# A change to a kernel

A Trainium2 kernel in raw Bass. Each change is traced through the code before it is run; then its result is given, and at the end why.

## The inputs

From the reference program:

~~~python
kernel_name = 'mk_adj_ffn_d1_adj_r2_55b7b3'
_drawn_inputs = setup_inputs
def setup_inputs(seed: int=0):
    np.random.seed(seed)
    _w = jnp.asarray
    def _rec_inputs():
        import jax
        import jax.numpy as jnp
        _gk = jax.random.key(seed)
        x = 7.22e-05 + 1 * jax.random.normal(jax.random.fold_in(_gk, 1), (1354, 512), jnp.float32)
        _a = jax.random.bernoulli(jax.random.fold_in(_gk, 2), 0.0014771, (1354, 1354))
        _a = jnp.logical_or(_a, jnp.swapaxes(_a, -1, -2))
        _a = jnp.logical_or(_a, jnp.eye(1354, dtype=bool))
        adj = _a.astype(jnp.int32)
        return (x, adj)
    x, adj = _rec_inputs()
    def _L0_gnn_setup():
        import jax, jax.numpy as jnp
        import numpy as np
        N = 4096
        F_IN = 512
        F_OUT = 512
        ALPHA = 0.2
        NEG_INF = -9000000000000000.0
        key = jax.random.key(seed)
        k0, k1, k2, k3, k4 = jax.random.split(key, 5)
        input = jax.random.normal(k0, (N, F_IN), dtype=jnp.float32)
        W = jax.random.normal(k1, (F_IN, F_OUT), dtype=jnp.float32) * np.sqrt(2.0 / (F_IN + F_OUT)).astype(np.float32)
        a1 = jax.random.normal(k2, (F_OUT, 1), dtype=jnp.float32) * 0.05
        a2 = jax.random.normal(k3, (F_OUT, 1), dtype=jnp.float32) * 0.05
        adj = jax.random.randint(k4, (N, N), 0, 2, dtype=jnp.int32)
        return {'input': input, 'adj': adj, 'W': W, 'a1': a1, 'a2': a2}
    _L0_gnn_all = _L0_gnn_setup()
    _L0_gnn_in = {k: v for k, v in _L0_gnn_all.items() if k in ('W', 'a1', 'a2')}
    del _L0_gnn_all
    def _L0_ffn_setup():
        import jax, jax.numpy as jnp
        import numpy as np
        key = jax.random.key(seed)
        ks = jax.random.split(key, 5)
        B, T, D, E = (4, 1024, 512, 8)
        inputs = jax.random.normal(ks[0], (B, T, D), dtype=jnp.float32)
        Wr = jax.random.normal(ks[1], (D, E), dtype=jnp.float32) * 0.02
        br = jnp.zeros((E,), dtype=jnp.float32)
        W1 = jax.random.normal(ks[2], (E, D, D), dtype=jnp.float32) * 0.02
        b1 = jnp.zeros((E, D), dtype=jnp.float32)
        W2 = jax.random.normal(ks[3], (E, D, D), dtype=jnp.float32) * 0.02
        b2 = jnp.zeros((E, D), dtype=jnp.float32)
        return {'inputs': inputs, 'Wr': Wr, 'br': br, 'W1': W1, 'b1': b1, 'W2': W2, 'b2': b2}
    _L0_ffn_all = _L0_ffn_setup()
    _L0_ffn_in = {k: v for k, v in _L0_ffn_all.items() if k in ('Wr', 'br', 'W1', 'b1', 'W2', 'b2')}
    del _L0_ffn_all
    return {'x': x, 'adj': adj, 'L0_gnn_W': _L0_gnn_in['W'], 'L0_gnn_a1': _L0_gnn_in['a1'], 'L0_gnn_a2': _L0_gnn_in['a2'], 'L0_ffn_Wr': _L0_ffn_in['Wr'], 'L0_ffn_br': _L0_ffn_in['br'], 'L0_ffn_W1': _L0_ffn_in['W1'], 'L0_ffn_b1': _L0_ffn_in['b1'], 'L0_ffn_W2': _L0_ffn_in['W2'], 'L0_ffn_b2': _L0_ffn_in['b2']}
def setup_inputs(seed=0):
    import zlib
    import numpy as np
    out = dict(_drawn_inputs(seed))
    spreads = {'L0_ffn_br': (0.0, 0.517), 'L0_ffn_b1': (0.0, 0.8), 'L0_ffn_b2': (0.0, 0.41)}
    factors = {'L0_ffn_Wr': 2.811, 'L0_ffn_W1': 8.0, 'L0_ffn_W2': 5.857}
    for name, (base, spread) in spreads.items():
        noise = np.random.default_rng([zlib.crc32(name.encode()), seed]).standard_normal(out[name].shape)
        drawn = base * np.exp(spread * noise) if base else spread * noise
        out[name] = jnp.asarray(drawn.astype(out[name].dtype))
    for name, factor in factors.items():
        out[name] = (out[name] * factor).astype(out[name].dtype)
    return out
~~~

## The kernel

This version passes the check below. Parts that the changes do not touch are left out, as marked.

~~~python
from contextlib import ExitStack
import concourse.bass as bass
from concourse import mybir
ALU = mybir.AluOpType
ACT = mybir.ActivationFunctionType
AX = mybir.AxisListType
F32 = mybir.dt.float32
F32R = mybir.dt.float32r
BF16 = mybir.dt.bfloat16
I32 = mybir.dt.int32
U32 = mybir.dt.uint32
P = 128
# ... lines 13 to 16 left out
def gat_moe(nc, x, adj, W, a1, a2, Wr, br, W1, b1, W2, b2, out):
    N, D = x.shape
    E = Wr.shape[1]
    KC = D // P
    NT = (N + P - 1) // P
    TAIL = N - (NT - 1) * P
    CAP = N // E - 1
# ... lines 24 to 30 stand in the diff
    BANKS3 = (0, 4, 8, NT)
    assert D == 512 and E == 8 and P < CAP <= 2 * P and CAP == 2 * HALF and NT == 11 and TAIL < P
    x1_d = nc.dram_tensor("x1_rows", [N, ROW], F32).ap()
    def rows(t):
        return TAIL if isinstance(t, int) and t == NT - 1 else P
    def there(t, n=NT):
        return not isinstance(t, int) or 0 <= t < n
    with ExitStack() as ctx:
        def sb(name, shape, dt=F32):
            return ctx.enter_context(nc.sbuf_tensor(name, shape, dt))
        def sem(name):
            return ctx.enter_context(nc.semaphore(name))
        x_all = sb("x_all", [P, NT, ROW])
        h_hi = sb("h_hi", [P, NT, D], F32R)
        h_lo = sb("h_lo", [P, NT, D], F32R)
        w_raw = sb("w_raw", [P, KC, WC])
        w_hi = sb("w_hi", [P, KC, WC], F32R)
        w_lo = sb("w_lo", [P, KC, WC], F32R)
# ... lines 49 to 51 left out
        adj_s = sb("adj_s", [P, 3, N], I32)
        wide = sb("wide", [P, 2, N])
        score2, f2b = wide[:, 0, :], wide[:, 1, :]
        prob = sb("prob", [P, 2, N])
# ... lines 56 to 58 left out
        w1_s, w2_s = w12[:, 0:2, :, :], w12[:, 2:4, :, :]
        xn = w12[:, :, :, :].rearrange("p i c n -> p (i c) n")[:, 0:NT, :]
        ident = sb("ident", [P, P])
        upto = sb("upto", [P, P], BF16)
        ones = sb("ones", [P, P], BF16)
        vecs = sb("vecs", [P, 4, D])
        a_b, wa2_b = (vecs[:, 0, :], vecs[:, 1, :]), vecs[:, 2, :]
        wr_s = sb("wr_s", [P, KC, E])
        br_b = sb("br_b", [P, E])
        b_cols = sb("b_cols", [P, 2, E * KC])
        half = sb("half", [P, 1])
        rev_e = sb("rev_e", [P, E])
        token1 = sb("token1", [P, NT])
        place1 = sb("place1", [P, CAP])
# ... lines 73 to 87 left out
        logit = sb("logit", [P, NT, E])
        lmax = sb("lmax", [P, NT])
        below = sb("below", [P, NT, E])
        first = sb("first", [P, NT, E])
        firstm = sb("firstm", [P, NT])
        expl = sb("expl", [P, NT, E])
# ... lines 94 to 109 stand in the diff
        gx_t = [prob[:, i, 0:KC * CAP].rearrange("p (c n) -> p c n", c=KC) for i in range(2)]
        hid = [adj_s[:, i, 0:KC * CAP].bitcast(F32).rearrange("p (c n) -> p c n", c=KC) for i in range(2)]
        eo_t = [adj_s[:, i, KC * CAP:2 * KC * CAP].bitcast(F32).rearrange("p (c n) -> p c n", c=KC)
# ... lines 113 to 118 stand in the diff
        banks = [ctx.enter_context(nc.psum_tensor(f"bank{i}", [P, 512], F32)) for i in range(8)]
        xt_ps = (banks[0], banks[1])
        h_ps = ((banks[2], banks[3]), (banks[4], banks[5]))
        row_ps, b_ps = (banks[6], banks[7], banks[1]), banks[0]
# ... lines 123 to 129 stand in the diff
        s_w = [sem(f"s_w{c}") for c in range(KC)]
        s_a = [sem("s_a1"), sem("s_a2")]
        s_small, s_bias = sem("s_small"), sem("s_bias")
        s_adj = [sem(f"s_adj{i}") for i in range(3)]
        s_w1 = [sem("s_w1_0"), sem("s_w1_1")]
# ... lines 135 to 143 left out
        s_row, s_f2b, s_bt, s_bc = (sem(n) for n in ("s_row", "s_f2b", "s_bt", "s_bc"))
        s_pen, s_fmax, s_zmax, s_rmax, s_off = (
            sem(n) for n in ("s_pen", "s_fmax", "s_zmax", "s_rmax", "s_off"))
        s_low, s_arg, s_prob, s_rinv = (sem(n) for n in ("s_low", "s_arg", "s_prob", "s_rinv"))
        s_pt = [sem(f"s_pt{b}") for b in range(3)]
# ... lines 149 to 167 stand in the diff
            return (t - par) * (each // 2) + each
        def after(eng, sem_, t, lag):
            if not isinstance(t, int) or t >= lag:
                eng.wait_ge(sem_, t - (lag - 1))
# ... lines 172 to 179 left out
        def sweep(eng, step, lag, ahead, n, first=2, start=None):
# ... lines 181 to 189 left out
        @block.sync
# ... lines 191 to 197 stand in the diff
                sp.dma_start(a_b[i], a.rearrange("n o -> (n o)").partition_broadcast(P)).then_inc(s_a[i], 16)
            sp.wait_ge(s_w[0], 16)
            for t in range(2, NT):
                load_x(t)
            sp.dma_start(wr_s[:, :, :], Wr.rearrange("(c p) e -> p c e", p=P)).then_inc(s_small, 16)
            sp.dma_start(br_b[:, :], br.partition_broadcast(P)).then_inc(s_small, 16)
            def load_adj(t):
                R = rows(t)
                if t >= 3:
                    sp.wait_ge(s_prob, t - 2)
                sp.dma_start(adj_s[0:R, t % 3, :], adj[t * P:t * P + R, :]).then_inc(s_adj[t % 3], 16)
# ... lines 209 to 219 stand in the diff
                sp.dma_start(w1_s[:, par, :, :], v1.rearrange("(c p) n -> p c n", p=P)).then_inc(s_w1[par], 16)
            def load_w2(e, par):
                v2 = W2[e, :, :] if isinstance(e, int) else W2[bass.ds(e, 1), :, :].rearrange("a k n -> (a k) n")
                after_halves(sp, s_eo, e, 2)
                sp.dma_start(w2_s[:, par, :, :], v2.rearrange("(c p) n -> p c n", p=P)).then_inc(s_w2[par], 16)
# ... lines 225 to 245 left out
        def _(pool):
# ... lines 247 to 288 left out
            def residual(t):
                R = rows(t)
                pool.wait_ge(s_relu, t + 1)
                pool.tensor_tensor(x_all[0:R, t, 0:D], x_all[0:R, t, 0:D], relu_s[0:R, :], ALU.add).then_inc(s_x1, 1)
            def power2(t):
# ... lines 294 to 304 stand in the diff
                                            bass.IndirectOffsetOnAxis(ap=src[0:HALF, j, e:e + 1], axis=0)
                                            ).then_inc(s_x1g[e], 16)
            def scatter_out(e):
                for j in range(2):
                    pool.wait_ge(s_fin, e * 2 + j + 1)
# ... lines 310 to 321 stand in the diff
                if e < E:
                    pool.wait_ge(s_gt, e - 1)
                    gather_x1(e)
            for e in range(E - 2, E):
# ... lines 326 to 331 stand in the diff
            act.activation(lmax[:, 0:1], half[:, :], ACT.Identity)
            def normal(t):
                R = rows(t)
                act.wait_ge(s_x[t], 16)
# ... lines 336 to 348 left out
            def h_high(t):
                R, par = rows(t), t % 2
                act.wait_ge(s_h, t + 1)
                for j in range(2):
                    ins = act.activation(h_hi[0:R, t, j * H0:(j + 1) * H0], h_ps[par][j][0:R, 0:H0], ACT.Copy)
                ins.then_inc(s_hhi, 1)
# ... lines 355 to 443 left out
            def exps(t):
                R, par = rows(t), t % 2
                act.wait_ge(s_arg, t + 1)
                after(act, s_pt[2], t, 2)
                after(act, s_rinv, t, 2)
                act.activation(prob[0:R, par, :], arg[t % 3][0:R, :], ACT.Exp,
                               accum_out=rsum[0:R, par, :]).then_inc(s_prob, 1)
            def x2_copy(t, par):
                R = rows(t)
                act.wait_ge(s_x2t, t + 1)
                v = x2_ps[:, :].rearrange("p (c n) -> p c n", c=KC)
                act.activation(x2t[:, par, :, 0:R], v[:, :, 0:R], ACT.Copy).then_inc(s_x2, 1)
            def exp_below(b):
                t0, t1 = BATCH[b]
                act.wait_ge(s_below, b + 1)
                act.activation(expl[:, t0:t1, :], below[:, t0:t1, :], ACT.Exp).then_inc(s_expl, 1)
            low_slope(0)
            x_high(10)
            h_high(8)
            exps(0)
            h_high(9)
# ... lines 465 to 479 stand in the diff
                par = t % 2
# ... lines 481 to 484 left out
                if t + 2 < NT:
                    exps(t + 2)
                p_high(t + 1, 1 - par, 1)
# ... lines 488 to 503 stand in the diff
                ins.then_inc(s_gxt, 1)
# ... lines 505 to 512 left out
            def eo_bias_low(e, par):
                act.wait_ge(s_eo, e * 2 + 1)
                after_halves(act, s_y, e, 2)
                for c in range(KC // 2):
                    ins = act.activation(eo_t[par][:, c, :], eo_ps[0][:, c * CAP:(c + 1) * CAP],
                                         ACT.Identity, bias=b_cols[:, 1, bass.ds(e * KC + c, 1)])
                ins.then_inc(s_eol, 1)
            act.wait_ge(s_bc, 1)
            def expert(e, par):
# ... lines 522 to 536 stand in the diff
                dve.wait_ge(s_stat, t + 1)
# ... lines 538 to 603 left out
            def penalty(t):
                R = rows(t)
                adj_in(dve, t)
                dve.tensor_scalar(arg[t % 3][0:R, :], adj_s[0:R, t % 3, :], 0.0, MASKED,
                                  ALU.is_le, ALU.mult).then_inc(s_pen, 1)
# ... lines 609 to 631 left out
            def sum_inverse(t, par):
                R = rows(t)
                dve.wait_ge(s_prob, t + 1)
                after(dve, s_relu, t, 2)
                dve.reciprocal(rinv[0:R, par, :], rsum[0:R, par, :]).then_inc(s_rinv, 1)
            def p_low(t, par, b):
                R = rows(t)
                dve.wait_ge(s_phi[b], t + 1)
                k0, k1 = BANKS3[b], BANKS3[b + 1]
                v = (pt_ps if t else pt0_ps)[b][:, 0:(k1 - k0) * P].rearrange("p (k n) -> p k n", n=P)
                if b < 2:
                    dve.tensor_tensor(pt_lo[:, par, k0:k1, 0:R], v[:, :, 0:R],
                                      pt_hi[:, par, k0:k1, 0:R].bitcast(F32), ALU.subtract).then_inc(s_plo[b], 1)
                else:
                    dve.tensor_tensor(pt_lo[:, par, k0:k1 - 1, 0:R], v[:, 0:k1 - k0 - 1, 0:R],
                                      pt_hi[:, par, k0:k1 - 1, 0:R].bitcast(F32), ALU.subtract)
                    dve.tensor_tensor(pt_lo[0:TAIL, par, k1 - 1, 0:R], v[0:TAIL, k1 - k0 - 1, 0:R],
                                      pt_hi[0:TAIL, par, k1 - 1, 0:R].bitcast(F32), ALU.subtract
                                      ).then_inc(s_plo[b], 1)
# ... lines 651 to 654 left out
            def stats2(t, par):
                R = rows(t)
                dve.wait_ge(s_x1, t + 1)
                dve.bn_stats(stat2[0:R, :], x_all[0:R, t, 0:D]).then_inc(s_stat2, 1)
            def variance2(t, par):
                R = rows(t)
                hold(dve, s_stat2, t + 1)
# ... lines 662 to 677 stand in the diff
                by_e = [P, n, E]
                dve.wait_ge(s_lg, t1)
                dve.tensor_reduce(lmax[:, t0:t1], logit[:, t0:t1, :], AX.X, ALU.max).then_inc(s_lmax, 1)
# ... lines 681 to 688 left out
                dve.tensor_reduce(firstm[:, t0:t1], first[:, t0:t1, :], AX.X, ALU.max).then_inc(s_firstm, 1)
                dve.wait_ge(s_firstm, b + 1)
# ... lines 691 to 738 stand in the diff
            scores(0)
# ... lines 740 to 748 left out
            p_low(0, 0, 0)
            p_low(0, 0, 1)
# ... lines 751 to 764 stand in the diff
            dve.wait_ge(s_const, 8)
            dve.wait_ge(s_small, 32)
            for t in range(1, NT - 1):
# ... lines 768 to 777 left out
                    scores(t + 3)
# ... lines 779 to 812 stand in the diff
                                  ALU.mult).then_inc(s_scale, 1)
                dve.wait_ge(s_scale, e + 1)
                for j in range(2):
                    dve.tensor_scalar(xg[0:HALF, par, j, :], x1_g[e][0:HALF, j, 0:D], x1_g[e][0:HALF, j, D:D + 1],
                                      scale_s[0:HALF, par, j:j + 1], ALU.subtract, ALU.mult).then_inc(s_xg, 1)
            def eo_bias_high(e):
# ... lines 819 to 821 left out
                for c in range(KC // 2, KC):
                    ins = dve.tensor_scalar(eo_t[e % 2][:, c, :], eo_ps[1][:, (c % 2) * CAP:(c % 2 + 1) * CAP],
# ... lines 824 to 829 stand in the diff
                    v = x1_g[e][0:HALF, j, 0:D]
# ... lines 831 to 837 stand in the diff
                if e >= 1:
# ... lines 839 to 842 left out
        def _(pe):
# ... lines 844 to 852 stand in the diff
                if t == 0:
# ... lines 854 to 866 left out
            def h_raw(t, j):
                c0, c1 = ((0, H0), (H0, WC))[j]
# ... lines 869 to 933 left out
            def attend(t, par, b):
# ... lines 935 to 945 left out
                if b == 2:
# ... lines 947 to 961 stand in the diff
                                    start=(c == 0), stop=(c == KC - 1))
                ins.then_inc(s_logit, 1)
            def positions(b):
# ... lines 965 to 979 stand in the diff
                                    start=False, stop=(s == t1 - 2))
                ins.then_inc(s_post, 1)
            def dispatch(b):
# ... lines 983 to 999 stand in the diff
# ... lines 1000 to 1020 left out
            for j in range(2):
                ins = pe.transpose(b_ps[:, j * E * KC:(j + 1) * E * KC], b_rows[:, j, :],
# ... lines 1023 to 1057 stand in the diff
                for c in range(KC):
                    o = (c % 2) * CAP
                    for j in range(2):
# ... lines 1061 to 1068 stand in the diff
                    if f % 2 == 1:
                        ins.then_inc(done, 1)
            def first_layer(e, par):
# ... lines 1072 to 1078 stand in the diff
                after(pe, s_eol, e, 1)
                after(pe, s_eov, e, 1)
                layer(eo_ps, w2_s[:, par, :, :], hid[par], s_eo)
            def out_turn(e, par):
                after_halves(pe, s_fin, e, 1)
                for half_, done in ((0, s_eol), (1, s_eov)):
                    pe.wait_ge(done, e + 1)
                    for j in range(2):
                        for c in range(half_ * KC // 2, (half_ + 1) * KC // 2):
                            ins = pe.transpose(y_ps[j][0:HALF, c * P:(c + 1) * P],
                                               eo_t[par][:, c, j * HALF:(j + 1) * HALF],
                                               ident[:, :])
                        if half_:
                            ins.then_inc(s_y, 1)
# ... lines 1093 to 1108 stand in the diff
def kernel(**inputs):
# ... lines 1110 to 1124 left out
~~~

## The check

Each version is built for the chip and then run in the instruction-level simulator with its race detector on. The run must end, and the outputs must be finite and agree with the reference within bounds. A version can fail by a data race, a semaphore race, a deadlock, NaN or inf, wrong values, a read of memory that it has not written, or a refusal by the build. The simulator fills memory that was never written with NaN and refuses most reads of bytes that still belong to an earlier tile.

## Change 1, to the kernel above

~~~diff
--- before.py
+++ after.py
@@ -24,7 +24,8 @@
     HALF = CAP // 2
     ROW = D + 2
     NOWHERE = 5000
-    BATCH = ((0, 8), (8, NT))
+    BATCH = ((0, 8), (8, NT - 1), (NT - 1, NT))
+    EARLY = 8
     FCOL = 6
     H0 = D // 2
     WC = D + 2
@@ -94,16 +95,22 @@
         zsum = sb("zsum", [P, NT])
         gate = sb("gate", [P, NT])
         onehot = sb("onehot", [P, NT, E], BF16)
-        what = sb("what", [P, NT, E, 2])
-        posm = sb("posm", [P, NT, E])
+        what = sb("what", [P, NT, E, 3], F32R)
+        gparts = sb("gparts", [P, NT, 2], F32R)
+        posm = first
         pos = sb("pos", [P, NT])
         relu_s = w_raw[:, 0, 0:D]
-        xn2 = w_raw[:, 2:4, 0:D]
+        xn2 = (w_raw[:, 2, 0:D], w_raw[:, 3, 0:D], adj_s[:, 0, 0:D].bitcast(F32))
+        xg0 = adj_s[:, 2, 0:2 * D].bitcast(F32).rearrange("p (j n) -> p j n", j=2)
         b_rows = w_raw[0:E * KC, 1, 0:2 * P].rearrange("q (j p) -> q j p", j=2)
         dot = prob[:, 1, 0:2 * D].rearrange("p (i n) -> p i n", i=2)
         junks = [v[:, i * D:(i + 1) * D] for v in (prob[:, 0, :], prob[:, 1, :], score2, f2b) for i in range(2)]
         arg = [adj_s[:, i, :].bitcast(F32) for i in range(3)]
-        slot_is = prob[:, :, :].rearrange("p i n -> p (i n)")[:, 0:NT * CAP].rearrange("p (t n) -> p t n", t=NT)
+        slot_is = [v[:, :, :].rearrange("p c n -> p (c n)")[:, o:o + (t1 - t0) * CAP].rearrange(
+            "p (t n) -> p t n", n=CAP) for v, o, (t0, t1) in ((w_hi, 0, BATCH[0]), (w_lo, 0, BATCH[1]),
+                                                              (w_lo, 2 * CAP, BATCH[2]))]
+        place_e0 = wide[:, :, :].rearrange("p i n -> p (i n)")[:, 2 * ROW:2 * ROW + (NT - EARLY) * CAP].rearrange(
+            "p (t n) -> p t n", n=CAP)
         x1_g = [v[:, :, :].rearrange("p t n -> p (t n)")[:, i * 2 * ROW:(i + 1) * 2 * ROW].rearrange(
             "p (j n) -> p j n", j=2) for v, n in ((wide, 2), (vecs, 1), (x_all, E - 3)) for i in range(n)]
         xg = w_raw[:, :, 0:D].rearrange("p (i j) n -> p i j n", i=2)
@@ -113,6 +120,9 @@
                 for i in range(2)]
         gate_s = sb("gate_s", [P, 2, E])
         scale_s = sb("scale_s", [P, 2, 2])
+        src0 = sb("src0", [P, 2], U32)
+        sums = below[:, 0:6, :].rearrange("p t e -> p (t e)").rearrange("p (j e k) -> p j e k", j=2, k=3)
+        gate0 = sb("gate0", [P, 2])
         emp = sb("emp", [P, 2, E])
         dest = sb("dest", [P, 2, E], U32)
         src = sb("src", [P, 2, E], U32)
@@ -123,7 +133,7 @@
         pt_ps, pt0_ps = (banks[1], banks[2], banks[3]), (banks[6], banks[7], banks[1])
         o_ps = (banks[4], banks[5])
         x2_ps, logit_ps = banks[6], banks[7]
-        pos_ps, slots_ps = (banks[0], banks[3]), (banks[1], banks[2])
+        pos_ps, slots_ps, gx0_ps = (banks[0], banks[3], banks[3]), banks[1], (banks[0], banks[5])
         gx_ps, hid_ps, eo_ps, y_ps = ((banks[0], banks[1]), (banks[2], banks[3]),
                                       (banks[4], banks[5]), (banks[6], banks[7]))
         s_x = [sem(f"s_xin{t}") for t in range(NT)]
@@ -149,19 +159,22 @@
         s_phi = [sem(f"s_phi{b}") for b in range(3)]
         s_plo = [sem(f"s_plo{b}") for b in range(3)]
         s_o, s_relu, s_x1 = sem("s_o"), sem("s_relu"), sem("s_x1")
-        s_out = [sem("s_out0"), sem("s_out1")]
+        s_out, s_rows = sem("s_out"), [sem("s_rows0"), sem("s_rows1")]
         s_stat2, s_mv2, s_ve2, s_rstd2, s_xn2 = (
             sem(n) for n in ("s_stat2", "s_mv2", "s_ve2", "s_rstd2", "s_xn2"))
         s_x2t, s_x2, s_logit = sem("s_x2t"), sem("s_x2"), sem("s_logit")
         s_lg, s_lmax, s_below, s_first, s_firstm, s_onehot = (
             sem(n) for n in ("s_lg", "s_lmax", "s_below", "s_first", "s_firstm", "s_onehot"))
-        s_expl, s_zsum, s_gate, s_what = (sem(n) for n in ("s_expl", "s_zsum", "s_gate", "s_what"))
+        s_expl, s_zsum, s_gate, s_ghi, s_glo, s_what = (
+            sem(n) for n in ("s_expl", "s_zsum", "s_gate", "s_ghi", "s_glo", "s_what"))
         s_post, s_posm, s_pos, s_slot, s_slots = (
             sem(n) for n in ("s_post", "s_posm", "s_pos", "s_slot", "s_slots"))
         s_src, s_gates, s_emp, s_dest, s_scale, s_xg = (
             sem(n) for n in ("s_src", "s_gates", "s_emp", "s_dest", "s_scale", "s_xg"))
         s_gt, s_gxt, s_hidv, s_eol, s_eov = (sem(n) for n in ("s_gt", "s_gxt", "s_hidv", "s_eol", "s_eov"))
         s_hid, s_eo, s_y, s_fin = (sem(n) for n in ("s_hid", "s_eo", "s_y", "s_fin"))
+        s_wrm, s_wrc, s_src0, s_gate0, s_e0, s_gx0, s_sums = (
+            sem(n) for n in ("s_wrm", "s_wrc", "s_src0", "s_gate0", "s_e0", "s_gx0", "s_sums"))
         s_x1g = [sem(f"s_x1g{e}") for e in range(E)]
         s_end = [sem("s_end0"), sem("s_end1")]
         def landed(t, par, each=16):
@@ -191,7 +204,8 @@
         def _(sp):
             def load_x(t):
                 R = rows(t)
-                sp.dma_start(x_all[0:R, t, 0:D], x[t * P:t * P + R, :]).then_inc(s_x[t], 16)
+                w = D if t else H0
+                sp.dma_start(x_all[0:R, t, 0:w], x[t * P:t * P + R, 0:w]).then_inc(s_x[t], 16)
             load_x(0)
             load_x(1)
             for a, i in ((a1, 0), (a2, 1)):
@@ -209,11 +223,11 @@
             def store_out(t):
                 R = rows(t)
                 sp.wait_ge(s_x1, t + 1)
-                sp.dma_start(out[t * P:t * P + R, :], x_all[0:R, t, 0:D]).then_inc(s_out[t % 2], 16)
+                sp.dma_start(out[t * P:t * P + R, :], x_all[0:R, t, 0:D]).then_inc(s_out, 16)
             def store_x1(t):
                 R = rows(t)
                 sp.wait_ge(s_rstd2, t + 1)
-                sp.dma_start(x1_d[t * P:t * P + R, :], x_all[0:R, t, :]).then_inc(s_out[t % 2], 16)
+                sp.dma_start(x1_d[t * P:t * P + R, :], x_all[0:R, t, :]).then_inc(s_rows[t // EARLY], 16)
             def load_w1(e, par):
                 v1 = W1[e, :, :] if isinstance(e, int) else W1[bass.ds(e, 1), :, :].rearrange("a k n -> (a k) n")
                 after_halves(sp, s_hid, e, 2)
@@ -294,11 +308,24 @@
                 R = rows(t)
                 pool.wait_ge(s_ve2, t + 1)
                 pool.tensor_tensor(x_all[0:R, t, D + 1:D + 2], ve2[0:R, :], half[0:R, :], ALU.pow).then_inc(s_rstd2, 1)
+            def gather_early():
+                pool.wait_ge(s_rows[0], 16 * EARLY)
+                pool.wait_ge(s_src0, 1)
+                for j in range(2):
+                    pool.indirect_dma_start(x1_g[0][0:HALF, j, :], None, x1_d[0:EARLY * P, :],
+                                            bass.IndirectOffsetOnAxis(ap=src0[0:HALF, j:j + 1], axis=0)
+                                            ).then_inc(s_x1g[0], 16)
             pool.wait_ge(s_const, 8)
             for t in range(NT):
                 if t < NT - 1:
                     residual(t)
+                if t == NT - 2:
+                    gather_early()
                 power2(t)
+            R = rows(NT - 1)
+            pool.wait_ge(s_rstd2, NT)
+            pool.tensor_scalar(xn2[NT - 1 - EARLY][0:R, :], x_all[0:R, NT - 1, 0:D], x_all[0:R, NT - 1, D:D + 1],
+                               x_all[0:R, NT - 1, D + 1:D + 2], ALU.subtract, ALU.mult).then_inc(s_xn2, 1)
             def gather_x1(e):
                 for j in range(2):
                     pool.indirect_dma_start(x1_g[e][0:HALF, j, :], None, x1_d,
@@ -310,12 +337,13 @@
                     pool.indirect_dma_start(out, bass.IndirectOffsetOnAxis(ap=dest[0:HALF, j, e:e + 1], axis=0),
                                             x1_g[e][0:HALF, j, 0:D], None, bounds_check=N - 1, oob_is_err=False
                                             ).then_inc(s_end[e % 2], 16)
-            pool.wait_ge(s_out[0], landed(10, 0, 32))
-            pool.wait_ge(s_out[1], landed(9, 1, 32))
-            pool.wait_ge(s_src, 2)
+            pool.wait_ge(s_out, 16 * NT)
+            pool.wait_ge(s_rows[1], 16 * (NT - EARLY))
+            pool.wait_ge(s_src, 1)
+            gather_x1(1)
+            pool.wait_ge(s_xg, 2)
             gather_x1(0)
-            gather_x1(1)
-            pool.wait_ge(s_dest, 2)
+            pool.wait_ge(s_dest, 1)
             for e in range(2, E + 2):
                 if e >= 4:
                     scatter_out(e - 4)
@@ -326,6 +354,7 @@
                 scatter_out(e)
         @block.scalar
         def _(act):
+            act.dma_start(x_all[:, 0, H0:D], x[0:P, H0:D]).then_inc(s_x[0], 16)
             for c in range(KC):
                 act.dma_start(w_raw[:, c, 0:D], W[c * P:(c + 1) * P, :]).then_inc(s_w[c], 16)
             act.wait_ge(s_const, 1)
@@ -465,15 +494,15 @@
             for b in range(3):
                 p_high(0, 0, b)
             low_slope(1)
+            h_high(10)
             exps(1)
-            h_high(10)
             act.wait_ge(s_bt, 1)
             act.activation(b_cols[:, :, :], b_ps[:, 0:2 * E * KC].rearrange("p (j n) -> p j n", j=2),
                            ACT.Copy).then_inc(s_bc, 1)
             low_slope(2)
             p_high(1, 1, 0)
+            exps(2)
             p_high(1, 1, 1)
-            exps(2)
             p_high(1, 1, 2)
             low_slope(3)
             for t in range(1, NT - 1):
@@ -488,16 +517,21 @@
                 if t + 3 < NT:
                     low_slope(t + 3)
                 p_high(t + 1, 1 - par, 2)
+            exp_below(0)
+            x2_copy(NT - 3, 0)
             relu_out(NT - 2, 1)
-            x2_copy(NT - 3, 0)
-            exp_below(0)
             x2_copy(NT - 2, 1)
+            exp_below(1)
             relu_out(NT - 1, 0)
             x2_copy(NT - 1, 0)
-            exp_below(1)
+            exp_below(2)
             def gx_copy(e, par):
                 act.wait_ge(s_gt, e + 1)
                 after_halves(act, s_hid, e, 2)
+                if isinstance(e, int) and e == 0:
+                    act.activation(gx_t[0][:, 0:2, :], gx0_ps[0][:, 0:2 * CAP].rearrange("p (c n) -> p c n", c=2),
+                                   ACT.Copy).then_inc(s_gxt, 1)
+                    return
                 for j in range(2):
                     ins = act.activation(gx_t[par][:, 2 * j:2 * j + 2, :],
                                          gx_ps[j][:, 0:2 * CAP].rearrange("p (c n) -> p c n", c=2), ACT.Copy)
@@ -522,15 +556,17 @@
                 if there(e, E):
                     hid_relu(e, par)
                 if there(e + 1, E):
+                    if isinstance(e, int) and e == 0:
+                        eo_bias_low(e, par)
                     gx_copy(e + 1, 1 - par)
-                if there(e, E):
+                if there(e, E) and not (isinstance(e, int) and e == 0):
                     eo_bias_low(e, par)
             sweep(act, expert, 0, 1, E)
         @block.vector
         def _(dve):
             def spread(t):
                 R = rows(t)
-                dve.wait_ge(s_x[t], 16)
+                dve.wait_ge(s_x[t], 16 if t else 32)
                 dve.bn_stats(stat[0:R, t, :], x_all[0:R, t, 0:D]).then_inc(s_stat, 1)
             def moments(t):
                 R = rows(t)
@@ -662,16 +698,21 @@
                 dve.bn_aggr(x_all[0:R, t, D:D + 2], stat2[0:R, :]).then_inc(s_mv2, 1)
                 dve.wait_ge(s_mv2, t + 1)
                 dve.tensor_scalar(ve2[0:R, :], x_all[0:R, t, D + 1:D + 2], EPS, None, ALU.add).then_inc(s_ve2, 1)
-            def normal2(t, par):
+            def normal2(t):
                 R = rows(t)
                 dve.wait_ge(s_rstd2, t + 1)
-                after(dve, s_x2t, t, 2)
-                dve.tensor_scalar(xn2[0:R, par, :], x_all[0:R, t, 0:D], x_all[0:R, t, D:D + 1],
+                dve.tensor_scalar(xn2[t - EARLY][0:R, :], x_all[0:R, t, 0:D], x_all[0:R, t, D:D + 1],
                                   x_all[0:R, t, D + 1:D + 2], ALU.subtract, ALU.mult).then_inc(s_xn2, 1)
             def biased(t):
                 R = rows(t)
                 dve.wait_ge(s_logit, t + 1)
-                dve.tensor_tensor(logit[0:R, t, :], logit_ps[0:R, 0:E], br_b[0:R, :], ALU.add).then_inc(s_lg, 1)
+                dve.wait_ge(s_rstd2, t + 1)
+                dve.scalar_tensor_tensor(logit[0:R, t, :], logit_ps[0:R, 0:E], x_all[0:R, t, D + 1:D + 2], br_b[0:R, :],
+                                         ALU.mult, ALU.add).then_inc(s_lg, 1)
+            def wr_center():
+                dve.wait_ge(s_wrm, 1)
+                dve.scalar_tensor_tensor(wr_s[:, :, :], logit_ps[:, 0:E].unsqueeze(1).broadcast_to([P, KC, E]), 2.0 / D,
+                                         wr_s[:, :, :], ALU.mult, ALU.add).then_inc(s_wrc, 1)
             def choose(b):
                 t0, t1 = BATCH[b]
                 n = t1 - t0
@@ -691,48 +732,85 @@
                 dve.tensor_tensor(onehot[:, t0:t1, :], rev_e[:, :].unsqueeze(1).broadcast_to(by_e),
                                   firstm[:, t0:t1].unsqueeze(2).broadcast_to(by_e), ALU.is_equal
                                   ).then_inc(s_onehot, 1)
+            def gates(b):
+                t0, t1 = BATCH[b]
+                dve.wait_ge(s_expl, b + 1)
+                dve.tensor_reduce(zsum[:, t0:t1], expl[:, t0:t1, :], AX.X, ALU.add).then_inc(s_zsum, 1)
+                dve.wait_ge(s_zsum, b + 1)
+                dve.reciprocal(gate[:, t0:t1], zsum[:, t0:t1]).then_inc(s_gate, 1)
             def token_and_gate(b):
                 t0, t1 = BATCH[b]
-                by_e = [P, t1 - t0, E]
-                dve.wait_ge(s_expl, b + 1)
-                dve.tensor_reduce(zsum[:, t0:t1], expl[:, t0:t1, :], AX.X, ALU.add).then_inc(s_zsum, 1)
+                n = t1 - t0
+                by_e = [P, n, E]
                 dve.wait_ge(s_onehot, b + 1)
                 dve.tensor_tensor(what[:, t0:t1, :, 0], onehot[:, t0:t1, :],
                                   token1[:, t0:t1].unsqueeze(2).broadcast_to(by_e), ALU.mult)
-                dve.wait_ge(s_zsum, b + 1)
-                dve.reciprocal(gate[:, t0:t1], zsum[:, t0:t1]).then_inc(s_gate, 1)
                 dve.wait_ge(s_gate, b + 1)
-                dve.tensor_tensor(what[:, t0:t1, :, 1], onehot[:, t0:t1, :],
-                                  gate[:, t0:t1].unsqueeze(2).broadcast_to(by_e), ALU.mult).then_inc(s_what, 1)
-            def places(b):
+                dve.tensor_copy(gparts[:, t0:t1, 0], gate[:, t0:t1]).then_inc(s_ghi, 1)
+                dve.wait_ge(s_ghi, b + 1)
+                dve.tensor_tensor(gparts[:, t0:t1, 1], gate[:, t0:t1], gparts[:, t0:t1, 0].bitcast(F32),
+                                  ALU.subtract).then_inc(s_glo, 1)
+                dve.wait_ge(s_glo, b + 1)
+                for k in range(2):
+                    ins = dve.tensor_tensor(what[:, t0:t1, :, 1 + k], onehot[:, t0:t1, :],
+                                            gparts[:, t0:t1, k].bitcast(F32).unsqueeze(2).broadcast_to(by_e), ALU.mult)
+                ins.then_inc(s_what, 1)
+            def ranks(b):
                 t0, t1 = BATCH[b]
                 n = t1 - t0
                 dve.wait_ge(s_post, b + 1)
                 dve.tensor_tensor(posm[:, t0:t1, :], pos_ps[b][:, 0:n * E].rearrange("p (t e) -> p t e", t=n),
                                   onehot[:, t0:t1, :], ALU.mult).then_inc(s_posm, 1)
+            def places(b):
+                t0, t1 = BATCH[b]
+                n = t1 - t0
                 dve.wait_ge(s_posm, b + 1)
                 dve.tensor_reduce(pos[:, t0:t1], posm[:, t0:t1, :], AX.X, ALU.add).then_inc(s_pos, 1)
-                dve.wait_ge(s_pt[2], NT)
                 dve.wait_ge(s_pos, b + 1)
-                dve.tensor_tensor(slot_is[:, t0:t1, :], place1[:, :].unsqueeze(1).broadcast_to([P, n, CAP]),
+                dve.tensor_tensor(slot_is[b][:, :, :], place1[:, :].unsqueeze(1).broadcast_to([P, n, CAP]),
                                   pos[:, t0:t1].unsqueeze(2).broadcast_to([P, n, CAP]), ALU.is_equal
                                   ).then_inc(s_slot, 1)
+            def places_first(b, t):
+                dve.wait_ge(s_posm, b + 1)
+                dve.wait_ge(s_gate, b + 1)
+                dve.tensor_scalar(place_e0[:, t - EARLY, :], place1[:, :], posm[:, t, 0:1], gate[:, t:t + 1],
+                                  ALU.is_equal, ALU.mult).then_inc(s_e0, 1)
+            slot_sums = slots_ps[0:HALF, 0:2 * E * 3].rearrange("p (j e k) -> p j e k", j=2, k=3)
+            def sources_early():
+                dve.wait_ge(s_slots, 1)
+                dve.tensor_copy(sums[0:HALF, :, :, :], slot_sums).then_inc(s_sums, 1)
+                dve.wait_ge(s_sums, 1)
+                dve.tensor_scalar(src0[0:HALF, :], sums[0:HALF, :, 0, 0], 1.0, -1.0, ALU.max, ALU.add).then_inc(s_src0, 1)
+                dve.tensor_tensor(gate0[0:HALF, :], sums[0:HALF, :, 0, 1], sums[0:HALF, :, 0, 2], ALU.add
+                                  ).then_inc(s_gate0, 1)
             def sources():
-                token = [slots_ps[j][0:HALF, 0:2 * E].rearrange("p (e k) -> p e k", k=2)[:, :, 0] for j in range(2)]
-                gates = [slots_ps[j][0:HALF, 0:2 * E].rearrange("p (e k) -> p e k", k=2)[:, :, 1] for j in range(2)]
+                token = sums[0:HALF, :, :, 0]
+                dve.wait_ge(s_slots, 2)
+                dve.tensor_tensor(sums[0:HALF, :, :, :], slot_sums, sums[0:HALF, :, :, :], ALU.add).then_inc(s_sums, 1)
+                dve.wait_ge(s_sums, 2)
+                dve.tensor_scalar(src[0:HALF, :, :], token, 1.0, -1.0, ALU.max, ALU.add).then_inc(s_src, 1)
+                dve.tensor_scalar(emp[0:HALF, :, :], token, 1.0, float(NOWHERE), ALU.is_lt, ALU.mult).then_inc(s_emp, 1)
+                dve.tensor_tensor(gate_s[0:HALF, :, :], sums[0:HALF, :, :, 1], sums[0:HALF, :, :, 2], ALU.add
+                                  ).then_inc(s_gates, 1)
+                dve.wait_ge(s_emp, 1)
+                dve.scalar_tensor_tensor(dest[0:HALF, :, :], token, -1.0, emp[0:HALF, :, :], ALU.add,
+                                         ALU.max).then_inc(s_dest, 1)
+            def prepare_first():
+                dve.wait_ge(s_x1g[0], 32)
+                dve.wait_ge(s_gate0, 1)
+                dve.tensor_tensor(scale_s[0:HALF, 0, :], x1_g[0][0:HALF, :, D + 1], gate0[0:HALF, :],
+                                  ALU.mult).then_inc(s_scale, 1)
+                dve.wait_ge(s_scale, 1)
                 for j in range(2):
-                    dve.wait_ge(s_slots, j + 1)
-                    dve.tensor_scalar(src[0:HALF, j, :], token[j], 1.0, -1.0, ALU.max, ALU.add).then_inc(s_src, 1)
-                for j in range(2):
-                    dve.tensor_copy(gate_s[0:HALF, j, :], gates[j]).then_inc(s_gates, 1)
-                    dve.tensor_scalar(emp[0:HALF, j, :], token[j], 1.0, float(NOWHERE), ALU.is_lt,
-                                      ALU.mult).then_inc(s_emp, 1)
-                for j in range(2):
-                    dve.wait_ge(s_emp, j + 1)
-                    dve.scalar_tensor_tensor(dest[0:HALF, j, :], token[j], -1.0, emp[0:HALF, j, :], ALU.add,
-                                             ALU.max).then_inc(s_dest, 1)
+                    dve.tensor_scalar(xg0[0:HALF, j, :], x1_g[0][0:HALF, j, 0:D], x1_g[0][0:HALF, j, D:D + 1],
+                                      scale_s[0:HALF, 0, j:j + 1], ALU.subtract, ALU.mult).then_inc(s_xg, 1)
+            def gx_copy_first():
+                dve.wait_ge(s_gt, 1)
+                dve.tensor_copy(gx_t[0][:, 2:4, :], gx0_ps[1][:, 0:2 * CAP].rearrange("p (c n) -> p c n", c=2)
+                                ).then_inc(s_gx0, 1)
             penalty(0)
             penalty(1)
+            penalty(2)
             x_low(8)
             h_low(6)
             dve.wait_ge(s_f2b, 3)
@@ -751,14 +829,14 @@
             p_low(0, 0, 2)
             argument(1)
             h_low(10)
-            sum_inverse(0, 0)
-            penalty(2)
             scores(2)
             offsets(2)
+            sum_inverse(0, 0)
+            wr_center()
             p_low(1, 1, 0)
-            p_low(1, 1, 1)
             argument(2)
             sum_inverse(1, 1)
+            p_low(1, 1, 1)
             penalty(3)
             scores(3)
             offsets(3)
@@ -779,34 +857,50 @@
                 variance2(t - 1, 1 - par)
                 if t + 3 < NT:
                     offsets(t + 3)
+                if t == NT - 2:
+                    biased(t - 2)
+                    choose(0)
                 p_low(t + 1, 1 - par, 1)
-                normal2(t - 1, 1 - par)
-                if t >= 2:
+                if 2 <= t < NT - 2:
                     biased(t - 2)
+            gates(0)
+            token_and_gate(0)
+            ranks(0)
+            places(0)
             p_low(NT - 1, 0, 2)
-            choose(0)
+            normal2(NT - 3)
+            sources_early()
             biased(NT - 3)
             stats2(NT - 2, 1)
             variance2(NT - 2, 1)
-            normal2(NT - 2, 1)
-            places(0)
-            token_and_gate(0)
+            normal2(NT - 2)
+            prepare_first()
             biased(NT - 2)
+            choose(1)
+            gates(1)
+            token_and_gate(1)
             residual(NT - 1)
+            ranks(1)
+            places_first(1, NT - 3)
             stats2(NT - 1, 0)
             variance2(NT - 1, 0)
-            normal2(NT - 1, 0)
+            places_first(1, NT - 2)
             biased(NT - 1)
-            choose(1)
-            token_and_gate(1)
+            choose(2)
+            gates(2)
+            ranks(2)
+            places_first(2, NT - 1)
             places(1)
+            places(2)
+            gx_copy_first()
+            token_and_gate(2)
             sources()
             def prepare(e):
                 par = e % 2
                 dve.wait_ge(s_x1g[e], 32)
-                if e == 0:
-                    dve.wait_ge(s_gates, 2)
-                    dve.wait_ge(s_bt, 1)
+                if e == 1:
+                    dve.wait_ge(s_gates, 1)
+                    dve.wait_ge(s_gt, 1)
                 if e >= 2:
                     dve.wait_ge(s_gt, e - 1)
                 dve.tensor_tensor(scale_s[0:HALF, par, :], x1_g[e][0:HALF, :, D + 1], gate_s[0:HALF, :, e],
@@ -824,6 +918,8 @@
                                             b_cols[:, 1, e * KC + c:e * KC + c + 1], None, ALU.add)
                 ins.then_inc(s_eov, 1)
             def final(e):
+                if e == 0:
+                    dve.wait_ge(s_x1g[0], 64)
                 for j in range(2):
                     dve.wait_ge(s_y, e * 2 + j + 1)
                     dve.wait_ge(s_xg, e * 2 + j + 1)
@@ -831,7 +927,6 @@
                     dve.scalar_tensor_tensor(v, y_ps[j][0:HALF, :], gate_s[0:HALF, j, e:e + 1], v,
                                              ALU.mult, ALU.add).then_inc(s_fin, 1)
             dve.wait_ge(s_bc, 1)
-            prepare(0)
             for e in range(E + 1):
                 if e + 1 < E:
                     prepare(e + 1)
@@ -844,9 +939,9 @@
             pe.wait_ge(s_const, 2)
             def spin(n):
                 for _ in range(n):
-                    pe.matmul(y_ps[1][:, :], ones[:, :], ones[:, :].unsqueeze(1).broadcast_to([P, 4, P]),
+                    pe.matmul(hid_ps[0][:, :], ones[:, :], ones[:, :].unsqueeze(1).broadcast_to([P, 4, P]),
                               start=True, stop=True)
-            spin(10)
+            spin(14)
             pe.wait_ge(s_const, 3)
             def x_turn(t):
                 R, par = rows(t), t % 2
@@ -947,15 +1042,17 @@
                     ins.then_inc(s_o, 1)
             def x2_turn(t, par):
                 R = rows(t)
-                pe.wait_ge(s_xn2, t + 1)
+                pe.wait_ge(s_x1, t + 1)
                 after(pe, s_x2, t, 1)
                 for c in range(KC):
-                    ins = pe.transpose(x2_ps[:, c * P:c * P + R], xn2[0:R, par, c * P:(c + 1) * P],
+                    ins = pe.transpose(x2_ps[:, c * P:c * P + R], x_all[0:R, t, c * P:(c + 1) * P],
                                        ident[0:R, 0:R])
                 ins.then_inc(s_x2t, 1)
             def logits(t, par):
                 R = rows(t)
                 pe.wait_ge(s_x2, t + 1)
+                if t == 0:
+                    pe.wait_ge(s_wrc, 1)
                 after(pe, s_lg, t, 1)
                 for c in range(KC):
                     ins = pe.matmul(logit_ps[0:R, 0:E], x2t[:, par, c, 0:R], wr_s[:, c, :],
@@ -965,15 +1062,13 @@
                 t0, t1 = BATCH[b]
                 o = pos_ps[b][:, 0:(t1 - t0) * E]
                 pe.wait_ge(s_onehot, b + 1)
-                if b > 0:
-                    for s in range(t0):
-                        pe.matmul(o, ones[:, :], onehot[:, s, :].unsqueeze(1).broadcast_to([P, t1 - t0, E]),
-                                  start=(s == 0), stop=False)
-                full = t1 if rows(t1 - 1) == P else t1 - 1
-                ins = pe.matmul(o[:, 0:(full - t0) * E], upto[:, :], onehot[:, t0:full, :], start=(b == 0), stop=False)
-                if full < t1:
-                    pe.matmul(o[:, (full - t0) * E:], upto[0:TAIL, :], onehot[0:TAIL, full, :], start=False,
-                              stop=False)
+                if b == 1:
+                    pe.wait_ge(s_plo[2], NT)
+                for s in range(t0):
+                    pe.matmul(o, ones[:, :], onehot[:, s, :].unsqueeze(1).broadcast_to([P, t1 - t0, E]),
+                              start=(s == 0), stop=False)
+                R = rows(t1 - 1)
+                ins = pe.matmul(o, upto[0:R, :], onehot[0:R, t0:t1, :], start=(t0 == 0), stop=(t1 - t0 == 1))
                 for s in range(t0, t1 - 1):
                     ins = pe.matmul(o[:, (s + 1 - t0) * E:], ones[:, :],
                                     onehot[:, s, :].unsqueeze(1).broadcast_to([P, t1 - 1 - s, E]),
@@ -983,17 +1078,45 @@
                 t0, t1 = BATCH[b]
                 if b == 0:
                     pe.wait_ge(s_plo[0], NT)
-                    pe.wait_ge(s_plo[1], NT)
+                elif b == 1:
+                    pe.wait_ge(s_sums, 1)
                 pe.wait_ge(s_what, b + 1)
                 pe.wait_ge(s_slot, b + 1)
-                for j in range(2):
-                    for t in range(t0, t1):
-                        R = rows(t)
-                        ins = pe.matmul(slots_ps[j][0:HALF, 0:2 * E], slot_is[0:R, t, j * HALF:(j + 1) * HALF],
+                for t in range(t0, t1):
+                    R = rows(t)
+                    for j in range(2):
+                        ins = pe.matmul(slots_ps[0:HALF, j * E * 3:(j + 1) * E * 3],
+                                        slot_is[b][0:R, t - t0, j * HALF:(j + 1) * HALF],
                                         what[0:R, t, :, :].rearrange("p e k -> p (e k)"),
-                                        start=(t == 0), stop=(t == NT - 1))
-                    if t1 == NT:
-                        ins.then_inc(s_slots, 1)
+                                        start=(b != 2 and t == t0 and j == 0), stop=(b != 1 and t == t1 - 1 and j == 1))
+                if b != 1:
+                    ins.then_inc(s_slots, 1)
+            def wr_mean():
+                pe.wait_ge(s_small, 32)
+                pe.wait_ge(s_plo[1], 1)
+                for c in range(KC):
+                    ins = pe.matmul(logit_ps[:, 0:E], half[:, :].broadcast_to([P, P]), wr_s[:, c, :],
+                                    start=(c == 0), stop=(c == KC - 1))
+                ins.then_inc(s_wrm, 1)
+            def turn_first():
+                pe.wait_ge(s_xg, 2)
+                pe.wait_ge(s_relu, NT - 1)
+                for c in range(KC):
+                    o = (c % 2) * CAP
+                    for j in range(2):
+                        pe.matmul(gx0_ps[c // 2][:, o + j * HALF:o + (j + 1) * HALF],
+                                  xg0[0:HALF, j, c * P:(c + 1) * P], ident[0:HALF, 0:HALF],
+                                  start=(c % 2 == 0 and j == 0), stop=False)
+            def late_first(t, c0, c1):
+                R = rows(t)
+                pe.wait_ge(s_xn2, t - EARLY + 1)
+                pe.wait_ge(s_e0, t - EARLY + 1)
+                for c in range(c0, c1):
+                    o = (c % 2) * CAP
+                    ins = pe.matmul(gx0_ps[c // 2][:, o:o + CAP], xn2[t - EARLY][0:R, c * P:(c + 1) * P],
+                                    place_e0[0:R, t - EARLY, :], start=False, stop=(t == NT - 1 and c % 2 == 1))
+                if t == NT - 1 and c1 == KC:
+                    ins.then_inc(s_gt, 1)
             x_turn(0)
             h_raw(0, 0)
             x_turn(1)
@@ -1023,35 +1146,49 @@
                                    ident[0:E * KC, 0:E * KC])
             ins.then_inc(s_bt, 1)
             attend(0, 0, 0)
+            wr_mean()
             attend(0, 0, 1)
             for b in range(3):
                 p_turn(1, 1, b)
             attend(0, 0, 2)
             pe.wait_ge(s_const, 8)
-            pe.wait_ge(s_small, 32)
-            for t in range(1, NT - 1):
+            attend(1, 1, 0)
+            p_turn(2, 0, 0)
+            p_turn(2, 0, 1)
+            attend(1, 1, 1)
+            p_turn(2, 0, 2)
+            attend(1, 1, 2)
+            x2_turn(0, 0)
+            for t in range(2, NT - 1):
                 par = t % 2
                 p_turn(t + 1, 1 - par, 0)
                 attend(t, par, 0)
-                if t >= 2:
-                    logits(t - 2, par)
+                logits(t - 2, par)
                 p_turn(t + 1, 1 - par, 1)
                 attend(t, par, 1)
+                if t == NT - 2:
+                    positions(0)
                 p_turn(t + 1, 1 - par, 2)
                 attend(t, par, 2)
                 x2_turn(t - 1, 1 - par)
+            dispatch(0)
+            logits(NT - 3, 0)
             attend(NT - 1, 0, 0)
-            logits(NT - 3, 0)
+            x2_turn(NT - 2, 1)
             attend(NT - 1, 0, 1)
-            positions(0)
-            x2_turn(NT - 2, 1)
+            logits(NT - 2, 1)
             attend(NT - 1, 0, 2)
-            logits(NT - 2, 1)
-            dispatch(0)
+            positions(1)
+            turn_first()
             x2_turn(NT - 1, 0)
+            late_first(NT - 3, 0, 2)
             logits(NT - 1, 0)
-            positions(1)
-            dispatch(1)
+            late_first(NT - 3, 2, KC)
+            late_first(NT - 2, 0, 2)
+            positions(2)
+            late_first(NT - 2, 2, KC)
+            late_first(NT - 1, 0, KC)
+            spin(3)
             def in_turn(e, par):
                 pe.wait_ge(s_xg, e * 2 + 2)
                 after(pe, s_gxt, e, 1)
@@ -1061,8 +1198,8 @@
                         ins = pe.transpose(gx_ps[c // 2][:, o + j * HALF:o + (j + 1) * HALF],
                                            xg[0:HALF, par, j, c * P:(c + 1) * P], ident[0:HALF, 0:HALF])
                 ins.then_inc(s_gt, 1)
-            def layer(ps, w, v, done):
-                for f in range(KC):
+            def layer(ps, w, v, done, f0=0, f1=KC):
+                for f in range(f0, f1):
                     for c in range(KC):
                         ins = pe.matmul(ps[f // 2][:, (f % 2) * CAP:(f % 2 + 1) * CAP],
                                         w[:, c, f * P:(f + 1) * P], v[:, c, :], start=(c == 0), stop=(c == KC - 1))
@@ -1072,7 +1209,14 @@
                 pe.wait_ge(s_w1[par], landed(e, par))
                 pe.wait_ge(s_gxt, e + 1)
                 after(pe, s_hidv, e, 1)
-                layer(hid_ps, w1_s[:, par, :, :], gx_t[par], s_hid)
+                if isinstance(e, int) and e == 0:
+                    pe.wait_ge(s_gx0, 1)
+                    layer(hid_ps, w1_s[:, par, :, :], gx_t[par], s_hid, 0, KC // 2)
+                    dispatch(1)
+                    dispatch(2)
+                    layer(hid_ps, w1_s[:, par, :, :], gx_t[par], s_hid, KC // 2, KC)
+                else:
+                    layer(hid_ps, w1_s[:, par, :, :], gx_t[par], s_hid)
             def second_layer(e, par):
                 pe.wait_ge(s_w2[par], landed(e, par))
                 pe.wait_ge(s_hidv, e + 1)
@@ -1093,16 +1237,14 @@
             def expert(e, par):
                 if there(e, E):
                     first_layer(e, par)
-                if there(e + 1, E):
+                if there(e + 1, E) and not (isinstance(e, int) and e == 0):
                     in_turn(e + 1, 1 - par)
                 if there(e - 1, E):
                     out_turn(e - 1, 1 - par)
                 if there(e, E):
                     second_layer(e, par)
-            pe.wait_ge(s_lg, NT)
-            spin(24)
-            in_turn(0, 0)
-            spin(4)
+                if isinstance(e, int) and e == 0:
+                    in_turn(1, 1)
             sweep(pe, expert, 1, 1, E, start=0)
 _INS = ["x", "adj", "L0_gnn_W", "L0_gnn_a1", "L0_gnn_a2", "L0_ffn_Wr", "L0_ffn_br", "L0_ffn_W1",
         "L0_ffn_b1", "L0_ffn_W2", "L0_ffn_b2"]
~~~

### Trace

1. The hunks, in order.
- Constants: `BATCH` becomes (0,8),(8,10),(10,11); `EARLY = 8`.
- Buffers: `what` gets 3 columns in F32R; `gparts` is new; `posm = first`; `xn2` is w_raw rows 2 and 3 plus adj_s slot 0; `xg0` is adj_s slot 2; `slot_is` moves to w_hi/w_lo; `place_e0` lies in `wide`; `src0`, `gate0` and `sums` (in `below`) are new.
- PSUM: `pos_ps` is banks 0,3,3; `slots_ps` is bank 1; `gx0_ps` is banks 0 and 5.
- Semaphores: `s_out` is single, `s_rows` is a pair, and several more are added.
- Sync: `load_x(0)` loads only columns 0:H0; the stores use new semaphores.
- Pool: `gather_early`, normalisation of tile 10, and a second gather for expert 0.
- Scalar: a DMA of x tile 0 columns H0:D onto `s_x[0]`; reordered `exps`, `h_high` and tail; expert 0 is special.
- Vector: `spread(0)` waits for 32; centred Wr; scaled `biased`; a new routing tail.
- Tensor: `wr_mean`, `turn_first`, `late_first`; dispatch(1) and dispatch(2) inside the first layer of expert 0.

2. Sizes. N=1354, NT=11, TAIL=74, CAP=168, HALF=84, ROW=514, WC=514. w_hi holds 4*514=2056 words per partition and `slot_is[0]` needs 8*168=1344. In w_lo, batch 1 takes 0:336 and batch 2 takes 336:504. `place_e0` covers words 1028:1532 of wide's 2708. `sums` needs 2*8*3=48 words, which is `below` tiles 0 to 5. All fit.

3. `place_e0` shares words 1028:1532 with `x1_g[1]`. Can `gather_x1(1)` overwrite it early? Pool waits `s_src` 1, set in `sources()` after `s_slots` 2. That increment is from dispatch(2), which PE issues after `late_first`. Matmuls complete in program order, so the read precedes the gather.

4. `sums` against `exp_below(0)`: `gates(0)` waits `s_expl` 1 before `sources_early`, so Scalar has finished reading `below`. `posm = first`: `ranks` overwrites a batch's entries only after `choose` of that batch has reduced them and published `s_onehot`.

5. Centred Wr. `half` is the exponent of a `pow` giving rstd, hence -0.5. `wr_mean` gives -0.5 times the sum over 512; times `2.0 / D` that is minus the mean. `biased` multiplies by rstd, so logits equal those from the normalised rows. PE waits `s_plo[1]` 1 before using bank 7, and `logits(0)` waits `s_wrc` 1.

6. Pool against Vector around t=9. `residual(9)` needs `s_relu` 10; `gather_early` needs `s_rows[0]` 128 (tiles 0 to 7, 16 each) and `s_src0` 1. Vector reaches `sources_early` before `stats2(9)` and needs only dispatch(0), whose waits are `s_plo[0]` 11, `s_what` 1 and `s_slot` 1, all issued earlier on Vector. Then `prepare_first` gets `s_x1g[0]` 32, and `power2(9)` follows the gather. No cycle.

7. The tail. PE `positions(1)` waits `s_onehot` 2, from `choose(1)` after `biased(9)`; `logits(9)` precedes it on PE. `turn_first` needs `s_xg` 2, which is earlier on Vector. `residual(10)` needs `s_relu` 11; Scalar reaches it after `exp_below(1)`, whose `choose(1)` comes earlier on Vector. The chain moves.

8. PSUM. Bank 3: `positions(1)` waits `s_plo[2]` 11; `positions(2)` waits `s_onehot` 3, after `ranks(1)`. Bank 1: dispatch(1) starts with start=True after `s_sums` 1; the j=1 columns find cleared bits and overwrite; dispatch(2) accumulates. Bank 5: `turn_first` waits `s_relu` 10. The indexing inside `attend` is left out, though tile 10 with par 0 points to bank 4. Bank 3 as `hid_ps[1]` comes after `s_gx0`, which follows `ranks(2)` on Vector.

9. gx0 values. Slots empty in tiles 0 to 7 gather row 0 with gate0 = 0, so xg0 is 0 there. Late tokens add xn2 times equality times gate. `start` appears only at c even, j=0, once per bank. Token numbers up to 1354 are small integers, and the gate is split into two F32R parts. The values agree.

10. Reuse for expert 0. `x1_g[0]` is regathered after `s_xg` 2, bringing `s_x1g[0]` to 64, and `final(0)` waits 64. The earlier wait of 32 can be met only by the two early gathers, because the later ones are issued after `s_xg` 2. `prepare(1)` overwrites xn2[0] and xn2[1] after `s_gt` 1, which marks the end of `late_first`. `xn2[2]` is written by Pool after `s_rstd2` 11. This closes.

11. The split load of tile 0. Sync issues `x_all[0:R, t, 0:w]` with w=H0 and adds 16 to `s_x[0]`. Scalar issues `act.dma_start(x_all[:, 0, H0:D], ...)` and also adds 16 to `s_x[0]`. The issuers differ and nothing orders the two DMAs. The total is 32. `spread` was changed to `16 if t else 32`.

12. Are there other waits on `s_x[0]`? Scalar's `normal(t)` still has `act.wait_ge(s_x[t], 16)`, and no hunk touches it. For t=0 that threshold is half the total. It can be met by Sync's DMA, by Scalar's own, or by a mix, since the Trainium skill's DMA page says each DMA raises its semaphore in pieces from up to 16 engines, and that two DMAs in flight on one semaphore can fill each other's count. The value 16 therefore names no particular transfer.

13. Does a later wait repair it? The rest of `normal` is left out. It needs the mean and rstd, which derive from `spread(0)` with its wait for 32, so the data read itself is probably ordered and the values right. That would remove a data race, not the ambiguity of the wait: 16 on a semaphore raised by two unordered DMAs is a wait that different increments can meet. The other waits printed for semaphores with several DMAs in flight name the full total: `s_small` 32, `s_x1g` 32, `s_rows[0]` 128, `s_out` 176. The call `normal(0)` is presumably also in a left-out line; tile 0 must be normalised, and this function is the printed normaliser of the first phase.

14. Reordering on Scalar: `exps(2)` now precedes `p_high(1, 1, 1)`. It needs `s_arg` 3, and Vector now issues `argument(2)` after only `p_low(1, 1, 0)`. `s_rinv` 1 comes from the earlier `sum_inverse(0, 0)`. There is no deadlock.

15. Weighing. The routing tail, bank reuse and gathers close. The one fault found is the stale threshold in `normal(0)` on `s_x[0]`, which now has two unordered DMA producers. It stands near the kernel's start, so it would be met first. The forecast is a semaphore race; the remaining doubt is whether the detector accepts the wait because a stronger one follows.

Verdict before the run: it fails with a semaphore race (chance of passing: 30 in 100).

### Result

The version passed the check. It also gave the right result on a Trainium2 chip.

## Why change 1 passed

A near version failed with a semaphore race:

~~~text
SemaphoreRace: Pool (I-321) waits for semaphore $174 s_out0 >= 128, which can be met by SP (I-108) (incremented it to 80), SP (I-112) (incremented it to 96), SP (I-118) (incremented it to 112), SP (I-120) (incremented it to 128) and also by SP (I-118) (incremented it to 112), SP (I-120) (incremented it to 128), SP (I-126) (incremented it to 144), SP (I-128) (incremented it to 160): on hardware the wait may pass after either.
~~~

From that version to this one (the hunks that bear on the fault; 6 others are left out):

~~~diff
--- before.py
+++ after.py
@@ -159,5 +160,5 @@
         s_plo = [sem(f"s_plo{b}") for b in range(3)]
         s_o, s_relu, s_x1 = sem("s_o"), sem("s_relu"), sem("s_x1")
-        s_out = [sem("s_out0"), sem("s_out1")]
+        s_out, s_rows = sem("s_out"), [sem("s_rows0"), sem("s_rows1")]
         s_stat2, s_mv2, s_ve2, s_rstd2, s_xn2 = (
             sem(n) for n in ("s_stat2", "s_mv2", "s_ve2", "s_rstd2", "s_xn2"))
@@ -223,9 +224,9 @@
                 R = rows(t)
                 sp.wait_ge(s_x1, t + 1)
-                sp.dma_start(out[t * P:t * P + R, :], x_all[0:R, t, 0:D]).then_inc(s_out[t % 2], 16)
+                sp.dma_start(out[t * P:t * P + R, :], x_all[0:R, t, 0:D]).then_inc(s_out, 16)
             def store_x1(t):
                 R = rows(t)
                 sp.wait_ge(s_rstd2, t + 1)
-                sp.dma_start(x1_d[t * P:t * P + R, :], x_all[0:R, t, :]).then_inc(s_out[t % 2], 16)
+                sp.dma_start(x1_d[t * P:t * P + R, :], x_all[0:R, t, :]).then_inc(s_rows[t // EARLY], 16)
             def load_w1(e, par):
                 v1 = W1[e, :, :] if isinstance(e, int) else W1[bass.ds(e, 1), :, :].rearrange("a k n -> (a k) n")
@@ -309,9 +310,8 @@
                 pool.tensor_tensor(x_all[0:R, t, D + 1:D + 2], ve2[0:R, :], half[0:R, :], ALU.pow).then_inc(s_rstd2, 1)
             def gather_early():
-                pool.wait_ge(s_out[0], landed(EARLY - 2, 0, 32))
-                pool.wait_ge(s_out[1], landed(EARLY - 1, 1, 32))
+                pool.wait_ge(s_rows[0], 16 * EARLY)
                 pool.wait_ge(s_src0, 1)
                 for j in range(2):
-                    pool.indirect_dma_start(x1_g[0][0:HALF, j, :], None, x1_d,
+                    pool.indirect_dma_start(x1_g[0][0:HALF, j, :], None, x1_d[0:EARLY * P, :],
                                             bass.IndirectOffsetOnAxis(ap=src0[0:HALF, j:j + 1], axis=0)
                                             ).then_inc(s_x1g[0], 16)
@@ -338,6 +338,6 @@
                                             x1_g[e][0:HALF, j, 0:D], None, bounds_check=N - 1, oob_is_err=False
                                             ).then_inc(s_end[e % 2], 16)
-            pool.wait_ge(s_out[0], landed(10, 0, 32))
-            pool.wait_ge(s_out[1], landed(9, 1, 32))
+            pool.wait_ge(s_out, 16 * NT)
+            pool.wait_ge(s_rows[1], 16 * (NT - EARLY))
             pool.wait_ge(s_src, 1)
             gather_x1(1)
~~~

The riskiest place is `gather_early`, which reads `x1_d` while Sync is still storing rows and outputs.

In the near version `store_out` and `store_x1` both raised `s_out[t % 2]`. The wait `landed(EARLY - 2, 0, 32)` is 6*16+32 = 128 on `s_out0`. Later stores carry that semaphore on to 144 and 160. The message says that I-126 and I-128 can supply counts in place of I-108 and I-112, so 128 did not prove that the even early tiles had landed. The Trainium skill gives the mechanism: up to 16 engines finish independently, and DMAs in flight on one semaphore can fill each other's count.

Now `store_x1` raises `s_rows[t // EARLY]`. Tiles 0 to 7 give 8*16 = 128 on `s_rows[0]`, and no other printed line adds to it. `pool.wait_ge(s_rows[0], 16 * EARLY)` therefore needs every increment. The source slice `x1_d[0:EARLY * P, :]` keeps the gather's declared range off the rows of tiles 8 to 10, whose stores may be in flight. The indices stay inside it, since batch 0 holds tokens 0 to 1023 and an empty slot gives 0. The late waits are full totals too: 176 on `s_out` and 48 on `s_rows[1]`.

The trace in hindsight. Step 12 counts correctly: 16 is half of what the two DMAs add to `s_x[0]`. Steps 13 and 15 went wrong. They took `act.wait_ge(s_x[t], 16)` with two DMAs on `s_x[0]` as the failure. Step 13 had already found that data derived from `spread(0)`, which waits for 32, probably orders the real read. It also assumed that `normal(0)` is called on a line it could not see. The pass shows only that no such wait was reported. Why there was no report is not pinned: the rest of `normal` and its calls are left out. On the chip a bare 16 names neither DMA, and safety would likely rest on that dependency.

Step 6 visited `s_rows[0]` 128 only for deadlock. The printed split `s_rows[t // EARLY]` shows that 128 is its whole total, as step 13 lists, and this is what clears the wait named in the message. Step 13 lists `s_x1g` 32 as a full total; for expert 0 the total is 64, and that wait is safe for the reason in step 10, because the second gather waits for `s_xg` 2. No step checked the narrowed `x1_d` source.

To carry over. When a change adds an early wait on a semaphore that several DMAs raise, check whether each DMA counted beyond the threshold is ordered after that wait or after the increments that the wait counts. If one is ordered after neither, the threshold names no set of transfers, whereas a semaphore whose whole total is the threshold does.
